# A change to a kernel

A Trainium2 kernel in raw Bass. Each change is traced through the code before it is run; then its result is given, and at the end why.

## The inputs

From the reference program:

~~~python
kernel_name = 'mk_gnn_resnorm_d2_gnn_r8_cd8d7b'
~~~

The reference program's inputs, by name, type and shape:

~~~text
x: float32 [1250, 1024]
src: int32 [40000]
dst: int32 [40000]
edge_type_2: int32 [40000]
L0_gnn_ln_weight: float32 [1024]
L0_gnn_W_rel: float32 [2, 1024, 286]
L0_gnn_W_root: float32 [1024, 286]
L0_gnn_conv_bias: float32 [286]
L0_gnn_wo_weight: float32 [286, 1024]
L1_gnn_ln_in_g: float32 [1024]
L1_gnn_ln_in_b: float32 [1024]
L1_gnn_W1: float32 [1024, 512]
L1_gnn_b1: float32 [512]
L1_gnn_W2: float32 [512, 256]
L1_gnn_b2: float32 [256]
L1_gnn_layer_Wa: float32 [3, 256, 256]
L1_gnn_layer_ba: float32 [3, 256]
L1_gnn_layer_Wb: float32 [3, 256, 256]
L1_gnn_layer_bb: float32 [3, 256]
L1_gnn_layer_ng: float32 [3, 256]
L1_gnn_layer_nb: float32 [3, 256]
L1_gnn_Wd1: float32 [256, 512]
L1_gnn_bd1: float32 [512]
L1_gnn_Wd2: float32 [512, 1024]
L1_gnn_bd2: float32 [1024]
L1_gnn_out_g: float32 [1024]
L1_gnn_out_b: float32 [1024]
~~~

## The kernel

This version passes the check below. Parts that the changes do not touch are left out, as marked.

~~~python
from contextlib import ExitStack
import concourse.bass as bass
from concourse import mybir
ALU = mybir.AluOpType
ACT = mybir.ActivationFunctionType
AX = mybir.AxisListType
F32 = mybir.dt.float32
F32R = mybir.dt.float32r
F16 = mybir.dt.float16
BF16 = mybir.dt.bfloat16
I32 = mybir.dt.int32
N, D, E = 1250, 1024, 40000
P = 125
T = N // P
PM = P // 16 * 16
KD = D // 128
R, F = 2, 286
FW = 3 * F
FH = FW // 2
FA = F // 2
YH = 2 * F + 4
FB = [128, 128, F - 256]
Q, QW = 4, D // 4
J = 4
H = 2
JH = J // H
LOW = 128
G = E // (P * J)
GP = G + 4
W = 11
NW = -(-N // W)
C = T * W
ND = N + 24
H1, HB, L = 512, 256, 3
K1, K2 = H1 // 128, HB // 128
SPAN = 16
ROUND = 1.5 * 2 ** 18
UG = KD + 1
PIECES = ((0, 1), (1, 2), (2, 4), (4, 6), (6, 8))
C0, CS = 374, 300
CH = [(0, 250), (250, 500), (750, 500)]
LAG = 3
CUT = 416
EPS0, EPS = 1e-6, 1e-5
def graph_kernel(nc, x, src, dst, typ, ln_w, w_rel, w_root, conv_b, wo, g_in, b_in, w1, b1, w2, b2,
                 wa, ba, wb, bb, ng, nb, wd1, bd1, wd2, bd2, g_out, b_out, out):
    with ExitStack() as ctx:
        top = [16512]
        def at(off, name, shape, dt):
            return nc.alloc_sbuf_tensor_at(name, shape, dt, offset=off)
        def size(shape, dt):
            n = 2 if dt in (F16, BF16) else 4
            for k in shape[1:]:
                n *= k
            return -(-n // 32) * 32
        def stack(base, items):
            got = []
            for name, shape, dt in items:
                got.append(at(base, name, shape, dt))
                base += size(shape, dt)
            return got, base
        (adj, ident, eps0, epsc, xt, bign, rs0, zero, rc), base = stack(top[0], [
            ("adj", [P, R, T, ND], F32R), ("ident", [128, 128], F32), ("eps0", [P, 1], F32),
            ("epsc", [P, 1], F32), ("xt", [P, D], F32), ("bign", [1, 2], I32), ("rs0", [P, 1], F32), ("zero", [P, 1], F32), ("rc", [P, 2, 2], F32)])
        y_base = base
        (y_hi, y_lo, y_root), base = stack(base, [
            ("y_hi", [P, T, YH], F32R), ("y_lo", [P, T, 2 * F], F32R), ("y_root", [P, T, F], F32)])
        lo_base = y_base + size([P, T, YH], F32R)
        y_f = at(lo_base, "y_f", [P, T, 2 * F], F32)
        (junk1,), end = stack(lo_base + 8 * 4 * 2 * F, [("junk1", [P, D], F32)])
        assert end <= base - size([P, T, F], F32)
        (src_i, dst_i, typ_i, e_code, e_mark, bounds, lnw8, iota_r), end = stack(base - size([P, T, F], F32), [
            (n, [G, J * P], d) for n, d in (("src_i", I32), ("dst_i", I32), ("typ_i", I32), ("e_code", F32), ("e_mark", F32))] + [
            ("bounds", [G, 2 * H], F32), ("lnw8", [KD, 128], F32), ("iota_r", [128, 128], F32)])
        assert end <= base
        (e_low, e_blk, gaps, ends), end = stack(lo_base + 4 * 4 * 2 * F, [
            ("e_low", [G, J * P], F32), ("e_blk", [G, J * P], F32), ("gaps", [1, 480], F32), ("ends", [1, 2, H * G], F32)])
        assert end <= lo_base + 8 * 4 * 2 * F
        p1 = base
        (w_all, xn, xnT, oh_low, oh_code, iota_c, iota_l, iota_i, edge, farC, codeF, lnw,
         mini, miniF, small1, signs), end1 = stack(p1, [
             ("w_all", [128, KD, FW], F32), ("xn", [P, D], F32), ("xnT", [128, KD, P], F32),
             ("oh_low", [P, 2, H, LOW, JH], BF16), ("oh_code", [P, 2, H, R * C, JH], BF16),
             ("iota_c", [P, R * C, JH], F16), ("iota_l", [P, LOW, JH], F16), ("iota_i", [128, 1], F32),
             ("edge", [P, 2, GP, J], F16), ("farC", [P, GP, J], F32),
             ("codeF", [P, GP, J], F16), ("lnw", [128, KD], F32),
             ("mini", [1, GP * H], I32), ("miniF", [1, GP * H], F32), ("small1", [P, 8], F32), ("signs", [1, 8], F32)])
        root_base = p1 - size([P, T, F], F32)
# ... lines 89 to 94 left out
        def x_of(v):
            return (xt, xn)[v]
# ... lines 97 to 103 left out
        (rT, wd1_s, wd2_s, nb_b, wb_s), end = stack(adj1, [
            ("rT", [128, K2, N], F32), ("wd1_s", [128, K2, H1], F32), ("wd2_s", [128, K1, D], F32),
            ("nb_b", [P, L, HB], F32), ("wb_s", [128, K2, HB], F32)])
        z_base = max(end, end3)
        (zT,), end = stack(z_base, [("zT", [128, K2, N], F32)])
        assert end <= adj1_end, (end, adj1_end)
        adj_x = at(top[0], "adj_x", [P, R, T, ND], F32)
        (dT, h3T, x_bo, s5, ot), end5 = stack(top[0], [
            ("dT", [128, K1, 2 * P], F32), ("h3T", [128, K2, 2 * P], F32), ("x_bo", [P, 2, D], F32),
            ("s5", [P, 2, D], F32), ("ot", [P, 2, D], F32)])
        assert end5 <= adj1
# ... lines 115 to 120 left out
        (w5, junk), end = stack(y_base + size([P, T, HB], F32) + size([128, K2, HB], F32) + size([128, K1, 2 * P], F32), [
            ("w5", [P, 2, D], F32), ("junk", [P, D], F32)])
        assert end <= end4
        (dT_odd,), end = stack(y_base + size([P, T, HB], F32) + size([128, K2, HB], F32), [("dT_odd", [128, K1, 2 * P], F32)])
# ... lines 125 to 131 left out
        pb = ctx.enter_context(nc.psum_tensor("banks", [128, 8, 512], F32))
        def sem(name):
            return ctx.enter_context(nc.semaphore(name))
# ... lines 135 to 146 left out
        lnw_ps, lnw_set, lows_ready, far_copied, far_ready, warm_set, bounds_ready, bounds_ps = (
            sem(n) for n in ("lnw_ps", "lnw_set", "lows_ready", "far_copied", "far_ready", "warm_set", "bounds_ready",
                             "bounds_ps"))
# ... lines 150 to 153 left out
        iotas, adj_zero, small_set = sem("iotas"), sem("adj_zero"), sem("small_set")
        adj_rest = sem("adj_rest")
        prep, edges_ready, edges_ps, codes_ready = (sem("prep"), sem("edges_ready"), sem("edges_ps"),
                                                    sem("codes_ready"))
        onehots, counts_mm, first_added, counts_free = (sem("onehots"), sem("counts_mm"), sem("first_added"),
                                                        sem("counts_free"))
# ... lines 160 to 162 left out
        s_codes, s_onehots, s_counts_mm, s_added = (sem("s_codes"), sem("s_onehots"),
                                                    sem("s_counts_mm"), sem("s_added"))
# ... lines 165 to 174 left out
        xh_ready, xhT_ps, hT_lo, hT_hi, r1_mm, r1_done, h_mm, h_done = (
            sem(n) for n in ("xh_ready", "xhT_ps", "hT_lo", "hT_hi", "r1_mm", "r1_done", "h_mm",
                             "h_done"))
        z_mm, z_lo, z_hi, wa_mm, r_lo, r_hi, wb_mm, z_b, z_stats, z_mv, z_sd, z_rstd = (
            sem(n) for n in ("z_mm", "z_lo", "z_hi", "wa_mm", "r_lo", "r_hi", "wb_mm", "z_b",
                             "z_stats", "z_mv", "z_sd", "z_rstd"))
        z_gain, z_bias = sem("z_gain"), sem("z_bias")
        hi_done, lo_done, adj_full = sem("hi_done"), sem("lo_done"), sem("adj_full")
        y_split, ones_set, crowd, big_ready, wide_set = (sem("y_split"), sem("ones_set"), sem("crowd"), sem("big_ready"),
                                                        sem("wide_set"))
# ... lines 185 to 188 left out
            sem(n) for n in ("o_gain", "o_res", "f_sq", "f_mv", "f_sd", "f_rstd", "f_shift", "f_done",
                             "xo_done"))
        tails_set = sem("tails_set")
        half_done, out_half = sem("half_done"), sem("out_half")
        half_mm, half_res, half_mean, half_sq, half_bias = (sem(n) for n in ("half_mm", "half_res", "half_mean", "half_sq",
                                                                            "half_bias"))
        out_done = [sem(f"out_done{u}") for u in range(2)]
        def window(b, q):
            return pb[0:P, b, q * R * C:(q + 1) * R * C].rearrange("p (r b w) -> p r b w", r=R, w=W)
        def wait_apart(eng, s, value):
            eng.wait_ge(s, 1)
            eng.wait_ge(s, value)
# ... lines 201 to 206 left out
            for r in range(R):
                eng.dma_start(w_all[:, ks, (r + 1) * F:(r + 2) * F],
                              w_rel[r, part].rearrange("(k p) f -> p k f", p=128)).then_inc(w_in[q], 16)
        def zeros(n):
            return zero[:, 0:1].rearrange("p (a b) -> p a b", a=1).broadcast_to([P, T, n])
        @block.sync
        def _(sp):
            def load_x(t, v):
                for rows in row_parts:
                    sp.dma_start(x_of(v)[rows], x_t[t][rows]).then_inc(xs_in[v], 16)
# ... lines 217 to 294 left out
        def _(pool):
            pool.iota(iota_r[:], [[1, 128]], base=0, channel_multiplier=0,
                      allow_small_or_imprecise_dtypes=True).then_inc(iotas, 1)
            pool.iota(iota_i[:], [[0, 1]], base=0, channel_multiplier=1,
                      allow_small_or_imprecise_dtypes=True).then_inc(iotas, 1)
            pool.wait_ge(small_set, 4)
            pool.iota(iota_c[:], [[16, R], [1, T], [32, W], [0, JH]], base=0, channel_multiplier=0,
                      allow_small_or_imprecise_dtypes=True).then_inc(iotas, 1)
            for c0 in (0, YH - 2):
                pool.tensor_scalar(y_hi[:, :, c0:c0 + 2], zero[:, 0:1].rearrange("p (a b) -> p a b", a=1).broadcast_to([P, T, 2]),
                                   1.0, None, ALU.add).then_inc(ones_set, 1)
            for t in range(T):
                pool.wait_ge(y_copied, 1 + t + 1)
                pool.tensor_tensor(y_lo[:, t], y_f[:, t], y_hi[:, t, 2:2 + 2 * F], ALU.subtract).then_inc(y_split, 1)
            def second_norm(t):
                pool.wait_ge(ln2_shift, t + 1)
                if t >= 2:
                    pool.wait_ge(xhT_ps, 2 * t - 2)
                pool.tensor_scalar(xh[:, t % 2], x1(t), small2[:, 2, t:t + 1], small2[:, 3, t:t + 1],
                                   ALU.mult, ALU.add).then_inc(xh_ready, 1)
            def low_part(t, made):
                pool.wait_ge(hi_done, made)
                pool.tensor_tensor(h_lo[:, t], h[:, t], h_hi[:, t], ALU.subtract).then_inc(lo_done, 1)
            def with_bd2(t):
                pool.wait_ge(xh_ready, t + 1)
                pool.tensor_tensor(x1(t), x1(t), bd2_b[:], ALU.add).then_inc(xb_done, 1)
            pool.wait_ge(adj_sum, T)
            for t in range(4):
                second_norm(t)
            pool.wait_ge(fin_in, 48)
            pool.tensor_tensor(bo_b[:], bo_b[:], bd2_b[:], ALU.subtract).then_inc(bo_less, 1)
            for c in range(T // 2):
                for t in (2 * c + 4, 2 * c + 5):
                    if t < T:
                        second_norm(t)
                for t in (2 * c, 2 * c + 1):
                    low_part(t, t + 1)
                for t in (2 * c, 2 * c + 1):
                    with_bd2(t)
            with pool.Fori(1, L) as i:
                for t in range(T):
                    low_part(t, i * T + t + 1)
            pool.wait_ge(z_mm, L * len(CH))
            pool.wait_ge(bo_less, 1)
            pool.wait_ge(xb_done, T)
            for t in range(T):
                if t >= 2:
                    pool.wait_ge(o_res, t - 1)
                pool.tensor_tensor(x_bo[:, t % 2], x1(t), bo_b[:], ALU.add).then_inc(xo_done, 1)
        @block.scalar
        def _(act):
            for s in (xnT_copied, y_copied, hT_lo, r1_done, d1_done):
                act.sem_inc(s, 1)
            def filled(r, cols, n):
                return act.activation(adj[:, r, :, cols], zeros(n), ACT.Copy)
            def squares(t, v):
                act.wait_ge(xs_in[v], 32)
                act.activation(junk1[:], x_of(v)[:], ACT.Square, accum_out=small1[:, v:v + 1]).then_inc(xn_sq, 1)
            def root_of(t, v):
                act.wait_ge(xn_sq, t + 1)
                act.activation(small1[:, 2 + v:3 + v], small1[:, v:v + 1], ACT.Sqrt, bias=eps0[:, 0:1],
                               scale=1.0 / D).then_inc(xn_sd, 1)
            def weigh(q):
                for i in range(4):
                    k = 4 * q + i
                    ins = act.activation(xnT[:, k], pb[:, 6 + q, i * P:(i + 1) * P], ACT.Copy,
                                         scale=lnw[:, k:k + 1])
                ins.then_inc(xnT_copied, 1)
            def evacuate(t, v):
                wait_apart(act, proj_mm, 1 + t * 2 + 2)
                act.wait_ge(xn_rstd, t + 1)
                root, hi = y_root[:, bass.ds(t, 1)], y_hi[:, bass.ds(t, 1)]
                root, hi = root.rearrange("p o f -> p (o f)"), hi.rearrange("p o f -> p (o f)")
                rstd = small1[:, 4 + v:5 + v]
                act.activation(root, pb[0:P, 2 + 2 * v, 0:F], ACT.Copy, scale=rstd)
                act.activation(hi[:, 2:2 + FA], pb[0:P, 2 + 2 * v, F:FH], ACT.Copy, scale=rstd)
                act.activation(hi[:, 2 + FA:2 + 2 * F], pb[0:P, 3 + 2 * v, 0:FH], ACT.Copy, scale=rstd)
                whole = y_f[:, bass.ds(t, 1)].rearrange("p o f -> p (o f)")
                act.activation(whole[:, 0:FA], pb[0:P, 2 + 2 * v, F:FH], ACT.Copy, scale=rstd)
                act.activation(whole[:, FA:2 * F], pb[0:P, 3 + 2 * v, 0:FH], ACT.Copy, scale=rstd).then_inc(y_copied, 1)
            def tile_of_1(t, v, uses, last, cleared=None):
                act.wait_ge(xnT_ps, t * 2 + 2)
                act.wait_ge(proj_mm, 1 + t * 2)
                weigh(1)
                if not last:
                    act.wait_ge(xs_in[1 - v], uses)
                    act.activation(junk1[:], x_of(1 - v)[:], ACT.Square,
                                   accum_out=small1[:, 1 - v:2 - v]).then_inc(xn_sq, 1)
                    act.wait_ge(xn_rstd, t)
                    root_of(t + 1, 1 - v)
                    act.wait_ge(xnT_ps, t * 2 + 3)
                    act.wait_ge(proj_mm, 1 + t * 2 + 1)
                    weigh(0)
                if cleared is not None:
                    filled(1 - v, bass.ds(cleared, CS), CS).then_inc(adj_rest, 1)
                evacuate(t, v)
            act.wait_ge(small_set, 1)
            act.activation(small1[:, 6:7], eps0[:, 0:1], ACT.Sqrt)
            for a, d, done in ((dst_i, dst, dst_in), (src_i, src, src_in), (typ_i, typ, typ_in)):
                act.dma_start(a[:], d.rearrange("(g e) -> g e", g=G)).then_inc(done, 16)
# ... lines 395 to 400 left out
            weigh(1)
            squares(0, 0)
            root_of(0, 0)
            act.wait_ge(small_set, 3)
            filled(0, slice(0, C0), C0).then_inc(adj_zero, 1)
            act.wait_ge(codes_ready, 1)
            act.copy(farC[:, 0:G], pb[0:P, 1, 0:J * G].rearrange("p (j g) -> p g j", j=J)).then_inc(far_copied, 1)
            act.wait_ge(xnT_ps, 3)
            act.wait_ge(proj_mm, 1 + 1)
            weigh(0)
            squares(1, 1)
            root_of(1, 1)
            evacuate(0, 0)
            with act.Fori(0, T // 2 - 2) as i:
                tile_of_1(i * 2 + 1, 1, i * 32 + 64, False, i * CS + C0)
                tile_of_1(i * 2 + 2, 0, i * 32 + 64, False, i * CS + C0)
            for t in (T - 3, T - 2):
                tile_of_1(t, t % 2, 32 * ((t + 1) // 2) + 32, False)
            tile_of_1(T - 1, 1, None, True)
            def elu_parts_of(t):
                act.wait_ge(neg_part, t + 1)
                act.activation(ybuf[:, 2], ybuf[:, 1], ACT.Exp)
                act.activation(ybuf[:, 3], ybuf[:, 0], ACT.Relu).then_inc(elu_parts, 1)
# ... lines 424 to 597 left out
        def _(pe):
            for s in (proj_mm, wo_mm, r1_mm, h_mm, d1_mm, d2_mm,):
                pe.sem_inc(s, 1)
            def turn_edges(f, a):
                for j in range(J):
                    ins = pe.transpose(pb[0:P, f, j * G:(j + 1) * G], a[:, j * P:(j + 1) * P], ident[0:G, 0:G])
                return ins
            def count(b):
                for q in range(H):
                    for j in range(JH):
                        ins = pe.matmul(pb[:, b, q * R * C:(q + 1) * R * C], oh_low[:, b, q, :, j],
                                        oh_code[:, b, q, :, j], start=(j == 0), stop=(j == JH - 1))
                return ins
            def turn(q, v):
                for i in range(4):
                    k = 4 * q + i
                    ins = pe.transpose(pb[:, 6 + q, i * P:(i + 1) * P], x_of(v)[:, k * 128:(k + 1) * 128], ident[0:P, 0:P])
                ins.then_inc(xnT_ps, 1)
            def products(u, v):
                for n in range(2):
                    ins = pe.matmul(pb[0:P, 2 + 2 * v + n, 0:FH], xnT[:, u], w_all[:, u, n * FH:(n + 1) * FH],
                                    start=(u == 0), stop=(u == KD - 1))
                if u in (3, KD - 1):
                    ins.then_inc(proj_mm, 1)
            def tile_of_1(t, v, g0, odd, rows, uses):
                def row(r):
                    pe.wait_ge(onehots, g0 + r + 1)
                    pe.wait_ge(counts_free, g0 + r + 1)
                    count((odd + r) % 2).then_inc(counts_mm, 1)
                extra = rows - KD
                for u in range(KD):
                    row(u if u <= 4 else u + extra)
                    if u == 0:
                        pe.wait_ge(xnT_copied, 1 + t * 2)
                        turn(1, v)
                        pe.wait_ge(xnT_copied, 1 + t * 2 + 1)
                        pe.wait_ge(y_copied, t)
                    if u == 4:
                        pe.wait_ge(xnT_copied, 1 + t * 2 + 2)
                        if uses is not None:
                            pe.wait_ge(xs_in[1 - v], uses)
                            turn(0, 1 - v)
                        if extra:
                            row(5)
                    products(u, v)
# ... lines 643 to 655 left out
            for u in range(KD):
# ... lines 657 to 670 left out
                    turn_edges(0, e_low)
                if u == 5:
                    pe.wait_ge(edges_ready, 1)
                    turn_edges(1, e_code).then_inc(edges_ps, 1)
                if u == KD - 1:
                    pe.wait_ge(xs_in[1], 32)
                    turn(0, 1)
                products(u, 0)
            pe.wait_ge(codes_ready, 1)
            pe.wait_ge(far_copied, 1)
            with pe.Fori(0, T // 2 - 1) as i:
                tile_of_1(i * 2 + 1, 1, i * (2 * UG), 0, UG, i * 32 + 64)
                tile_of_1(i * 2 + 2, 0, i * (2 * UG) + UG, UG % 2, UG, i * 32 + 64)
# ... lines 684 to 741 left out
            def relations(kind, a):
                for t in range(T):
                    if t >= 2:
                        pe.wait_ge(pre_elu, t - 1)
                    b = 2 * (t % 2)
                    for s in range(T):
                        if t > 0 and s == (T - 2 if t == 1 else T // 2):
                            turn_elu(t - 1)
# ... lines 750 to 765 left out
            with pe.If(big > 0):
                with pe.Fori(0, NW * G) as i:
                    pe.wait_ge(s_onehots, i + 1)
                    count(0).then_inc(s_counts_mm, 1)
                pe.wait_ge(adj_done, 1)
                relations(F32, adj_x)
            with pe.Else():
# ... lines 773 to 926 left out
                decode_2(c, 1, 1)
        @block.vector
        def _(dve):
            for s in (hT_hi, h_done, z_b, y_split, y_split, counts_free, counts_free, adj_rest, adj_rest):
                dve.sem_inc(s, 1)
            dve.memset(oh_code[:, 0], 0.0).then_inc(warm_set, 1)
            dve.memset(eps0[:], EPS0).then_inc(small_set, 1)
            dve.memset(epsc[:], EPS).then_inc(small_set, 1)
            dve.memset(zero[:], 0.0).then_inc(small_set, 1)
            dve.wait_ge(iotas, 2)
            dve.tensor_scalar(ident[:], iota_r[:], iota_i[:, 0:1], None, ALU.is_equal).then_inc(small_set, 1)
            dve.tensor_copy(iota_l[:], iota_r[0:P].rearrange("p (n o) -> p n o", o=1).broadcast_to([P, LOW, JH]))
            dve.memset(mini[:], 0)
            dve.memset(edge[:], 0.0)
            dve.memset(farC[:], 0.0).then_inc(prep, 1)
            dve.wait_ge(small_set, 4)
            dve.tensor_copy(adj[:, 1, :, 0:C0], zeros(C0)).then_inc(adj_zero, 1)
            dve.wait_ge(iotas, 3)
            dve.tensor_scalar(iota_c[:], iota_c[:], 1.0 / 32, None, ALU.mult)
            steps = [1]
            def step(ins):
                ins.then_inc(prep, 1)
                steps[0] += 1
                dve.wait_ge(prep, steps[0])
            def halves(a):
                return a[:].rearrange("g (q e) -> g q e", q=H)
            dve.wait_ge(dst_in, 16)
            dve.tensor_reduce(bounds[:, 0:H], halves(dst_i), AX.X, ALU.min)
            dve.tensor_reduce(bounds[:, H:2 * H], halves(dst_i), AX.X, ALU.max).then_inc(bounds_ready, 1)
            dve.wait_ge(src_in, 16)
            step(dve.tensor_scalar(e_blk[:], src_i[:], -float(P // 2), 1.0 / (32 * P), ALU.add, ALU.mult))
            step(dve.tensor_scalar(e_blk[:], e_blk[:], ROUND, None, ALU.add))
            step(dve.tensor_scalar(e_blk[:], e_blk[:], -ROUND, None, ALU.add))
            dve.scalar_tensor_tensor(e_low[:], e_blk[:], -float(32 * P), src_i[:], ALU.mult, ALU.add).then_inc(lows_ready, 1)
            dve.wait_ge(typ_in, 16)
            step(dve.scalar_tensor_tensor(e_mark[:], typ_i[:], 0.5, e_blk[:], ALU.mult, ALU.add))
            for q in range(H):
                part = slice(q * JH * P, (q + 1) * JH * P)
                ins = dve.scalar_tensor_tensor(e_code[:, part], dst_i[:, part], bounds[:, q:q + 1], e_mark[:, part],
                                               ALU.subtract, ALU.add)
            ins.then_inc(edges_ready, 1)
            dve.wait_ge(xn_sd, 1)
# ... lines 969 to 975 left out
            def sift(ins):
                ins.then_inc(crowd, 1)
                crowds[0] += 1
                dve.wait_ge(crowd, crowds[0])
            NG = G * H
            NS = NG - SPAN
            dve.memset(gaps[0:1, NG - 1:NG], 0.0)
            dve.tensor_tensor(gaps[0:1, 0:NG - 1], ends[0:1, 0, 1:NG], ends[0:1, 0, 0:NG - 1], ALU.subtract)
            dve.scalar_tensor_tensor(gaps[0:1, NG:NG + NS], ends[0:1, 0, SPAN:NG], -float(W), ends[0:1, 0, 0:NS], ALU.add, ALU.subtract)
            dve.scalar_tensor_tensor(gaps[0:1, 2 * NG + NS:2 * NG + NS + 3], iota_r[0:1, 7:20:6], 50.0,
                                     ends[0:1, 0, 4 * UG - 1:12 * UG:4 * UG], ALU.mult, ALU.subtract)
            sift(dve.scalar_tensor_tensor(gaps[0:1, NG + NS:2 * NG + NS], ends[0:1, 0], float(W - 1), ends[0:1, 1], ALU.add, ALU.subtract))
            sift(dve.tensor_reduce(signs[0:1, 0:1], gaps[0:1, 0:2 * NG + NS + 3], AX.X, ALU.min))
            dve.tensor_scalar(bign[0:1, 1:2], signs[0:1, 0:1], 0.0, None, ALU.is_ge)
            dve.tensor_scalar(bign[0:1, 0:1], signs[0:1, 0:1], 0.0, None, ALU.is_lt).then_inc(big_ready, 1)
            dve.wait_ge(edges_ps, 1)
# ... lines 992 to 994 left out
            def spread_out(a, g, n):
                return a[:, bass.ds(g, 1)].rearrange("p o (q j) -> p (o q) j", q=H).rearrange(
                    "p q (o j) -> p q o j", o=1).broadcast_to([P, H, n, JH])
            def both(a, n):
                return a[:].rearrange("p (o n) j -> p o n j", o=1).broadcast_to([P, H, n, JH])
            def lows(g, b):
                return dve.tensor_tensor(oh_low[:, b], both(iota_l, LOW), spread_out(edge[:, 0], g, LOW), ALU.is_equal)
            def codes(g, b, code):
                return dve.tensor_tensor(oh_code[:, b], both(iota_c, R * C), spread_out(code, g, R * C), ALU.is_equal)
            for g in range(2):
                lows(g, g)
                codes(g, g, edge[:, 1]).then_inc(onehots, 1)
            dve.wait_ge(adj_zero, 2)
            def bases(g):
                return nc.values_load_multi_w_load_instructions(
                    mini[0:1, bass.ds(g * H, H)], engines=[mybir.EngineType.DVE], min_val=0, max_val=N,
                    skip_runtime_bounds_check_because="the least dst of a half row, and every dst is a node")[1]
            def place(base, b, q, placed, done):
                if placed:
                    cols = adj[:, :, :, bass.ds(base[q], W)]
                    dve.tensor_tensor(cols, cols, window(b, q), ALU.add).then_inc(done, 1)
                else:
                    dve.sem_inc(done, 1)
            def tile_of_1(t, v, g0, odd, rows, placed):
                base = bases(g0)
                for u in range(rows):
                    if u == 5:
                        dve.wait_ge(y_copied, t)
                        dve.wait_ge(xn_sd, t + 1)
                        dve.reciprocal(small1[:, 4 + v:5 + v], small1[:, 2 + v:3 + v]).then_inc(xn_rstd, 1)
                    g, b = g0 + u, (odd + u) % 2
                    dve.wait_ge(counts_mm, g + 1)
                    dve.wait_ge(counts_free, g + 2)
                    place(base, b, 0, placed, first_added)
                    more = rows == UG or u + 2 < rows
                    if more:
                        lows(g + 2, b)
                    dve.wait_ge(first_added, g + 1)
                    place(base, b, 1, placed, counts_free)
                    if more:
                        codes(g + 2, b, edge[:, 1]).then_inc(onehots, 1)
                    if u + 1 < rows:
                        base = bases(g + 1)
            def counted(placed):
                with dve.Fori(0, T // 2 - 1) as i:
                    dve.wait_ge(adj_rest, i * 2 + 2)
                    tile_of_1(i * 2 + 1, 1, i * (2 * UG), 0, UG, placed)
                    tile_of_1(i * 2 + 2, 0, i * (2 * UG) + UG, UG % 2, UG, placed)
                tile_of_1(T - 1, 1, (T - 2) * UG, 0, G - (T - 2) * UG, placed)
            def far_counted():
                dve.wait_ge(counts_free, G + 2)
                dve.wait_ge(onehots, G)
                dve.wait_ge(far_copied, 1)
                dve.tensor_scalar(farC[:], farC[:], float(W), None, ALU.add).then_inc(far_ready, 1)
                dve.tensor_scalar(miniF[:], mini[:], -float(W), None, ALU.add).then_inc(far_ready, 1)
                dve.wait_ge(far_ready, 2)
                with dve.Fori(1, NW + 1) as w:
                    dve.tensor_scalar(farC[:], farC[:], -float(W), None, ALU.add).then_inc(s_codes, 1)
                    dve.tensor_scalar(miniF[:], miniF[:], float(W), float(N), ALU.add, ALU.min).then_inc(s_codes, 1)
                    dve.wait_ge(s_codes, w * 4 - 2)
                    dve.tensor_copy(codeF[:], farC[:]).then_inc(s_codes, 1)
                    dve.tensor_copy(mini[:], miniF[:]).then_inc(s_codes, 1)
                    with dve.Fori(0, G) as g:
                        dve.wait_ge(s_codes, w * 4)
                        lows(g, 0)
                        codes(g, 0, codeF).then_inc(s_onehots, 1)
                        dve.wait_ge(s_counts_mm, w * G - G + g + 1)
                        base = bases(g)
                        for q in range(H):
                            cols = adj_x[:, :, :, bass.ds(base[q], W)]
                            dve.tensor_tensor(cols, cols, window(0, q), ALU.add).then_inc(s_added, 1)
                            dve.wait_ge(s_added, (w * G - G + g) * H + q + 1)
            def after_counts():
                dve.memset(small1[:, 7:8], 0.0).then_inc(adj_done, 1)
# ... lines 1069 to 1175 left out
                into_encoder()
            with dve.Else():
                counted(False)
                dve.wait_ge(adj_rest, 2 * (T // 2 - 1))
                dve.memset(adj_x[:], 0.0).then_inc(wide_set, 1)
                dve.wait_ge(wide_set, 1)
                far_counted()
# ... lines 1183 to 1313 left out
_INS = ['x', 'src', 'dst', 'edge_type_2', 'L0_gnn_ln_weight', 'L0_gnn_W_rel', 'L0_gnn_W_root',
# ... lines 1315 to 1318 left out
def kernel(**inputs):
# ... lines 1320 to 1325 left out
    for name in _INS:
        a = _np.ascontiguousarray(inputs[name])
        arrays[f"in_{name}"] = a
        args.append(nc.dram_tensor(f"in_{name}", a.shape, _mybir.dt.from_np(a.dtype), kind="ExternalInput").ap())
    out = nc.dram_tensor("out_x", (N, D), F32, kind="ExternalOutput").ap()
# ... lines 1331 to 1334 left out
~~~

## The check

Each version is built for the chip and then run in the instruction-level simulator with its race detector on. The run must end, and the outputs must be finite and agree with the reference within bounds. A version can fail by a data race, a semaphore race, a deadlock, NaN or inf, wrong values, a read of memory that it has not written, or a refusal by the build. The simulator fills memory that was never written with NaN and refuses most reads of bytes that still belong to an earlier tile.

## Change 1, to the kernel above

~~~diff
--- before.py
+++ after.py
@@ -9,6 +9,7 @@
 F16 = mybir.dt.float16
 BF16 = mybir.dt.bfloat16
 I32 = mybir.dt.int32
+U8 = mybir.dt.uint8
 N, D, E = 1250, 1024, 40000
 P = 125
 T = N // P
@@ -33,7 +34,10 @@
 ND = N + 24
 H1, HB, L = 512, 256, 3
 K1, K2 = H1 // 128, HB // 128
-SPAN = 16
+SECOND = 256.0
+UNITS = float(2 ** 23)
+DONE = 2 * P
+FAR = 1e6
 ROUND = 1.5 * 2 ** 18
 UG = KD + 1
 PIECES = ((0, 1), (1, 2), (2, 4), (4, 6), (6, 8))
@@ -59,9 +63,9 @@
                 got.append(at(base, name, shape, dt))
                 base += size(shape, dt)
             return got, base
-        (adj, ident, eps0, epsc, xt, bign, rs0, zero, rc), base = stack(top[0], [
+        (adj, ident, eps0, epsc, xt, bign, rs0, zero, rc, units), base = stack(top[0], [
             ("adj", [P, R, T, ND], F32R), ("ident", [128, 128], F32), ("eps0", [P, 1], F32),
-            ("epsc", [P, 1], F32), ("xt", [P, D], F32), ("bign", [1, 2], I32), ("rs0", [P, 1], F32), ("zero", [P, 1], F32), ("rc", [P, 2, 2], F32)])
+            ("epsc", [P, 1], F32), ("xt", [P, D], F32), ("bign", [1, 2], I32), ("rs0", [P, 1], F32), ("zero", [P, 1], F32), ("rc", [P, 2, 2], F32), ("units", [P, 1], F32)])
         y_base = base
         (y_hi, y_lo, y_root), base = stack(base, [
             ("y_hi", [P, T, YH], F32R), ("y_lo", [P, T, 2 * F], F32R), ("y_root", [P, T, F], F32)])
@@ -69,20 +73,21 @@
         y_f = at(lo_base, "y_f", [P, T, 2 * F], F32)
         (junk1,), end = stack(lo_base + 8 * 4 * 2 * F, [("junk1", [P, D], F32)])
         assert end <= base - size([P, T, F], F32)
-        (src_i, dst_i, typ_i, e_code, e_mark, bounds, lnw8, iota_r), end = stack(base - size([P, T, F], F32), [
-            (n, [G, J * P], d) for n, d in (("src_i", I32), ("dst_i", I32), ("typ_i", I32), ("e_code", F32), ("e_mark", F32))] + [
-            ("bounds", [G, 2 * H], F32), ("lnw8", [KD, 128], F32), ("iota_r", [128, 128], F32)])
+        (src_i, dst_i, typ_i, e_code, e_val, bounds, fourths, tests, lnw8, iota_r), end = stack(base - size([P, T, F], F32), [
+            (n, [G, J * P], d) for n, d in (("src_i", I32), ("dst_i", I32), ("typ_i", I32), ("e_code", F32), ("e_val", F32))] + [
+            ("bounds", [G, 2 * H], F32), ("fourths", [G, 2, J], F32), ("tests", [G, 2 * J + 1], F32), ("lnw8", [KD, 128], F32), ("iota_r", [128, 128], F32)])
         assert end <= base
         (e_low, e_blk, gaps, ends), end = stack(lo_base + 4 * 4 * 2 * F, [
             ("e_low", [G, J * P], F32), ("e_blk", [G, J * P], F32), ("gaps", [1, 480], F32), ("ends", [1, 2, H * G], F32)])
         assert end <= lo_base + 8 * 4 * 2 * F
         p1 = base
-        (w_all, xn, xnT, oh_low, oh_code, iota_c, iota_l, iota_i, edge, farC, codeF, lnw,
+        (w_all, xn, xnT, oh_low, oh_code, oh_both, iota_c, iota_m, iota_l, iota_i, edge, value, farC, codeF, lnw,
          mini, miniF, small1, signs), end1 = stack(p1, [
              ("w_all", [128, KD, FW], F32), ("xn", [P, D], F32), ("xnT", [128, KD, P], F32),
-             ("oh_low", [P, 2, H, LOW, JH], BF16), ("oh_code", [P, 2, H, R * C, JH], BF16),
-             ("iota_c", [P, R * C, JH], F16), ("iota_l", [P, LOW, JH], F16), ("iota_i", [128, 1], F32),
-             ("edge", [P, 2, GP, J], F16), ("farC", [P, GP, J], F32),
+             ("oh_low", [P, 2, H, LOW, JH], BF16), ("oh_code", [P, 1, H, R * C, JH], BF16),
+             ("oh_both", [P, 2, H, C, JH], BF16),
+             ("iota_c", [P, R * C, JH], F16), ("iota_m", [P, C, JH], F16), ("iota_l", [P, LOW, JH], F16), ("iota_i", [128, 1], F32),
+             ("edge", [P, 2, GP, J], F16), ("value", [P, GP, J], F16), ("farC", [P, GP, J], F32),
              ("codeF", [P, GP, J], F16), ("lnw", [128, KD], F32),
              ("mini", [1, GP * H], I32), ("miniF", [1, GP * H], F32), ("small1", [P, 8], F32), ("signs", [1, 8], F32)])
         root_base = p1 - size([P, T, F], F32)
@@ -108,6 +113,8 @@
         (zT,), end = stack(z_base, [("zT", [128, K2, N], F32)])
         assert end <= adj1_end, (end, adj1_end)
         adj_x = at(top[0], "adj_x", [P, R, T, ND], F32)
+        cnt = at(top[0], "cnt", [P, T, ND], F32)
+        digits = at(top[0], "digits", [P, T, ND, 4], U8)
         (dT, h3T, x_bo, s5, ot), end5 = stack(top[0], [
             ("dT", [128, K1, 2 * P], F32), ("h3T", [128, K2, 2 * P], F32), ("x_bo", [P, 2, D], F32),
             ("s5", [P, 2, D], F32), ("ot", [P, 2, D], F32)])
@@ -189,11 +196,14 @@
             sem(n) for n in ("o_gain", "o_res", "f_sq", "f_mv", "f_sd", "f_rstd", "f_shift", "f_done",
                              "xo_done"))
         tails_set = sem("tails_set")
+        second_set, parted, codes_set = sem("second_set"), sem("parted"), sem("codes_set")
         half_done, out_half = sem("half_done"), sem("out_half")
         half_mm, half_res, half_mean, half_sq, half_bias = (sem(n) for n in ("half_mm", "half_res", "half_mean", "half_sq",
                                                                             "half_bias"))
         out_done = [sem(f"out_done{u}") for u in range(2)]
         def window(b, q):
+            return pb[0:P, b, q * C:(q + 1) * C].rearrange("p (b w) -> p b w", w=W)
+        def far_window(b, q):
             return pb[0:P, b, q * R * C:(q + 1) * R * C].rearrange("p (r b w) -> p r b w", r=R, w=W)
         def wait_apart(eng, s, value):
             eng.wait_ge(s, 1)
@@ -207,8 +217,8 @@
             for r in range(R):
                 eng.dma_start(w_all[:, ks, (r + 1) * F:(r + 2) * F],
                               w_rel[r, part].rearrange("(k p) f -> p k f", p=128)).then_inc(w_in[q], 16)
-        def zeros(n):
-            return zero[:, 0:1].rearrange("p (a b) -> p a b", a=1).broadcast_to([P, T, n])
+        def empty(n):
+            return units[:, 0:1].rearrange("p (a b) -> p a b", a=1).broadcast_to([P, T, n])
         @block.sync
         def _(sp):
             def load_x(t, v):
@@ -345,8 +355,14 @@
         def _(act):
             for s in (xnT_copied, y_copied, hT_lo, r1_done, d1_done):
                 act.sem_inc(s, 1)
-            def filled(r, cols, n):
-                return act.activation(adj[:, r, :, cols], zeros(n), ACT.Copy)
+            def filled(cols, n):
+                return act.activation(cnt[:, :, cols], empty(n), ACT.Copy)
+            def part(k, cols):
+                act.activation(adj[:, 1, :, cols], digits[:, :, cols, 1:2].rearrange("p t n o -> p t (n o)"),
+                               ACT.Copy).then_inc(second_set, 1)
+                act.wait_ge(second_set, k + 1)
+                act.activation(adj[:, 0, :, cols], digits[:, :, cols, 0:1].rearrange("p t n o -> p t (n o)"),
+                               ACT.Copy).then_inc(parted, 1)
             def squares(t, v):
                 act.wait_ge(xs_in[v], 32)
                 act.activation(junk1[:], x_of(v)[:], ACT.Square, accum_out=small1[:, v:v + 1]).then_inc(xn_sq, 1)
@@ -372,7 +388,7 @@
                 whole = y_f[:, bass.ds(t, 1)].rearrange("p o f -> p (o f)")
                 act.activation(whole[:, 0:FA], pb[0:P, 2 + 2 * v, F:FH], ACT.Copy, scale=rstd)
                 act.activation(whole[:, FA:2 * F], pb[0:P, 3 + 2 * v, 0:FH], ACT.Copy, scale=rstd).then_inc(y_copied, 1)
-            def tile_of_1(t, v, uses, last, cleared=None):
+            def tile_of_1(t, v, uses, last, cleared=None, complete=None):
                 act.wait_ge(xnT_ps, t * 2 + 2)
                 act.wait_ge(proj_mm, 1 + t * 2)
                 weigh(1)
@@ -386,9 +402,12 @@
                     act.wait_ge(proj_mm, 1 + t * 2 + 1)
                     weigh(0)
                 if cleared is not None:
-                    filled(1 - v, bass.ds(cleared, CS), CS).then_inc(adj_rest, 1)
+                    filled(bass.ds(cleared, CS), CS).then_inc(adj_rest, 1)
+                if complete is not None:
+                    act.wait_ge(counts_free, complete * (2 * UG) + 2 * UG + 2)
+                    part(complete, bass.ds(complete * DONE, DONE))
                 evacuate(t, v)
-            act.wait_ge(small_set, 1)
+            act.wait_ge(small_set, 3)
             act.activation(small1[:, 6:7], eps0[:, 0:1], ACT.Sqrt)
             for a, d, done in ((dst_i, dst, dst_in), (src_i, src, src_in), (typ_i, typ, typ_in)):
                 act.dma_start(a[:], d.rearrange("(g e) -> g e", g=G)).then_inc(done, 16)
@@ -401,8 +420,8 @@
             weigh(1)
             squares(0, 0)
             root_of(0, 0)
-            act.wait_ge(small_set, 3)
-            filled(0, slice(0, C0), C0).then_inc(adj_zero, 1)
+            act.wait_ge(edges_ps, 1)
+            act.copy(value[:, 0:G], pb[0:P, 4, 160:160 + J * G].rearrange("p (j g) -> p g j", j=J)).then_inc(far_copied, 1)
             act.wait_ge(codes_ready, 1)
             act.copy(farC[:, 0:G], pb[0:P, 1, 0:J * G].rearrange("p (j g) -> p g j", j=J)).then_inc(far_copied, 1)
             act.wait_ge(xnT_ps, 3)
@@ -411,12 +430,16 @@
             squares(1, 1)
             root_of(1, 1)
             evacuate(0, 0)
-            with act.Fori(0, T // 2 - 2) as i:
+            tile_of_1(1, 1, 64, False, C0)
+            tile_of_1(2, 0, 64, False)
+            with act.Fori(1, T // 2 - 2) as i:
                 tile_of_1(i * 2 + 1, 1, i * 32 + 64, False, i * CS + C0)
-                tile_of_1(i * 2 + 2, 0, i * 32 + 64, False, i * CS + C0)
-            for t in (T - 3, T - 2):
-                tile_of_1(t, t % 2, 32 * ((t + 1) // 2) + 32, False)
-            tile_of_1(T - 1, 1, None, True)
+                tile_of_1(i * 2 + 2, 0, i * 32 + 64, False, None, i - 1)
+            tile_of_1(T - 3, 1, 32 * (T // 2 - 1) + 32, False)
+            tile_of_1(T - 2, 0, 32 * (T // 2 - 1) + 32, False, None, T // 2 - 3)
+            tile_of_1(T - 1, 1, None, True, None, T // 2 - 2)
+            act.wait_ge(counts_free, G + 2)
+            part(T // 2 - 1, slice(N - DONE, N))
             def elu_parts_of(t):
                 act.wait_ge(neg_part, t + 1)
                 act.activation(ybuf[:, 2], ybuf[:, 1], ACT.Exp)
@@ -598,11 +621,17 @@
         def _(pe):
             for s in (proj_mm, wo_mm, r1_mm, h_mm, d1_mm, d2_mm,):
                 pe.sem_inc(s, 1)
-            def turn_edges(f, a):
+            def turn_edges(f, a, c0=0):
                 for j in range(J):
-                    ins = pe.transpose(pb[0:P, f, j * G:(j + 1) * G], a[:, j * P:(j + 1) * P], ident[0:G, 0:G])
+                    ins = pe.transpose(pb[0:P, f, c0 + j * G:c0 + (j + 1) * G], a[:, j * P:(j + 1) * P], ident[0:G, 0:G])
                 return ins
             def count(b):
+                for q in range(H):
+                    for j in range(JH):
+                        ins = pe.matmul(pb[:, b, q * C:(q + 1) * C], oh_low[:, b, q, :, j],
+                                        oh_both[:, b, q, :, j], start=(j == 0), stop=(j == JH - 1))
+                return ins
+            def far_count(b):
                 for q in range(H):
                     for j in range(JH):
                         ins = pe.matmul(pb[:, b, q * R * C:(q + 1) * R * C], oh_low[:, b, q, :, j],
@@ -671,13 +700,15 @@
                     turn_edges(0, e_low)
                 if u == 5:
                     pe.wait_ge(edges_ready, 1)
+                    pe.wait_ge(prep, 9)
+                    turn_edges(4, e_val, 160)
                     turn_edges(1, e_code).then_inc(edges_ps, 1)
                 if u == KD - 1:
                     pe.wait_ge(xs_in[1], 32)
                     turn(0, 1)
                 products(u, 0)
             pe.wait_ge(codes_ready, 1)
-            pe.wait_ge(far_copied, 1)
+            pe.wait_ge(far_copied, 2)
             with pe.Fori(0, T // 2 - 1) as i:
                 tile_of_1(i * 2 + 1, 1, i * (2 * UG), 0, UG, i * 32 + 64)
                 tile_of_1(i * 2 + 2, 0, i * (2 * UG) + UG, UG % 2, UG, i * 32 + 64)
@@ -743,6 +774,8 @@
                 for t in range(T):
                     if t >= 2:
                         pe.wait_ge(pre_elu, t - 1)
+                    if t % 2 == 0:
+                        pe.wait_ge(parted, t // 2 + 1)
                     b = 2 * (t % 2)
                     for s in range(T):
                         if t > 0 and s == (T - 2 if t == 1 else T // 2):
@@ -766,7 +799,7 @@
             with pe.If(big > 0):
                 with pe.Fori(0, NW * G) as i:
                     pe.wait_ge(s_onehots, i + 1)
-                    count(0).then_inc(s_counts_mm, 1)
+                    far_count(0).then_inc(s_counts_mm, 1)
                 pe.wait_ge(adj_done, 1)
                 relations(F32, adj_x)
             with pe.Else():
@@ -927,42 +960,54 @@
                 decode_2(c, 1, 1)
         @block.vector
         def _(dve):
-            for s in (hT_hi, h_done, z_b, y_split, y_split, counts_free, counts_free, adj_rest, adj_rest):
+            for s in (hT_hi, h_done, z_b, y_split, y_split, counts_free, counts_free, adj_rest):
                 dve.sem_inc(s, 1)
             dve.memset(oh_code[:, 0], 0.0).then_inc(warm_set, 1)
             dve.memset(eps0[:], EPS0).then_inc(small_set, 1)
             dve.memset(epsc[:], EPS).then_inc(small_set, 1)
+            dve.memset(units[:], UNITS)
             dve.memset(zero[:], 0.0).then_inc(small_set, 1)
             dve.wait_ge(iotas, 2)
             dve.tensor_scalar(ident[:], iota_r[:], iota_i[:, 0:1], None, ALU.is_equal).then_inc(small_set, 1)
             dve.tensor_copy(iota_l[:], iota_r[0:P].rearrange("p (n o) -> p n o", o=1).broadcast_to([P, LOW, JH]))
             dve.memset(mini[:], 0)
             dve.memset(edge[:], 0.0)
+            dve.memset(value[:], 0.0)
             dve.memset(farC[:], 0.0).then_inc(prep, 1)
             dve.wait_ge(small_set, 4)
-            dve.tensor_copy(adj[:, 1, :, 0:C0], zeros(C0)).then_inc(adj_zero, 1)
+            dve.memset(cnt[:, :, 0:C0], UNITS).then_inc(adj_zero, 1)
             dve.wait_ge(iotas, 3)
+            dve.tensor_scalar(iota_m[:], iota_c[:, 0:C], 1.0 / 32, None, ALU.mult).then_inc(iotas, 1)
+            dve.wait_ge(iotas, 4)
             dve.tensor_scalar(iota_c[:], iota_c[:], 1.0 / 32, None, ALU.mult)
             steps = [1]
             def step(ins):
                 ins.then_inc(prep, 1)
                 steps[0] += 1
                 dve.wait_ge(prep, steps[0])
-            def halves(a):
-                return a[:].rearrange("g (q e) -> g q e", q=H)
+            dst_4 = dst_i[:].rearrange("g (j e) -> g j e", j=J)
+            low_4, high_4 = fourths[:, 0], fourths[:, 1]
             dve.wait_ge(dst_in, 16)
-            dve.tensor_reduce(bounds[:, 0:H], halves(dst_i), AX.X, ALU.min)
-            dve.tensor_reduce(bounds[:, H:2 * H], halves(dst_i), AX.X, ALU.max).then_inc(bounds_ready, 1)
+            dve.tensor_reduce(low_4, dst_4, AX.X, ALU.min)
+            step(dve.tensor_reduce(high_4, dst_4, AX.X, ALU.max))
+            dve.tensor_tensor(bounds[:, 0:H], low_4[:, 0:J:2], low_4[:, 1:J:2], ALU.min)
+            dve.tensor_tensor(tests[:, 0:J], high_4, low_4, ALU.subtract)
+            dve.tensor_tensor(tests[:, J + H:2 * J], high_4[:, 0:J:2], high_4[:, 1:J:2], ALU.max)
+            step(dve.scalar_tensor_tensor(tests[:, J:J + H], low_4[:, 1:J:2], 1.0, high_4[:, 0:J:2], ALU.add, ALU.subtract))
+            step(dve.tensor_reduce(tests[:, 2 * J:2 * J + 1], tests[:, 0:J + H], AX.X, ALU.min))
+            step(dve.tensor_scalar(tests[:, 2 * J:2 * J + 1], tests[:, 2 * J:2 * J + 1], 1.0, FAR, ALU.is_lt, ALU.mult))
+            dve.tensor_scalar(bounds[:, H:2 * H], tests[:, J + H:2 * J], tests[:, 2 * J:2 * J + 1], None,
+                              ALU.add).then_inc(bounds_ready, 1)
             dve.wait_ge(src_in, 16)
             step(dve.tensor_scalar(e_blk[:], src_i[:], -float(P // 2), 1.0 / (32 * P), ALU.add, ALU.mult))
             step(dve.tensor_scalar(e_blk[:], e_blk[:], ROUND, None, ALU.add))
             step(dve.tensor_scalar(e_blk[:], e_blk[:], -ROUND, None, ALU.add))
             dve.scalar_tensor_tensor(e_low[:], e_blk[:], -float(32 * P), src_i[:], ALU.mult, ALU.add).then_inc(lows_ready, 1)
             dve.wait_ge(typ_in, 16)
-            step(dve.scalar_tensor_tensor(e_mark[:], typ_i[:], 0.5, e_blk[:], ALU.mult, ALU.add))
+            dve.tensor_scalar(e_val[:], typ_i[:], SECOND - 1.0, 1.0, ALU.mult, ALU.add)
             for q in range(H):
                 part = slice(q * JH * P, (q + 1) * JH * P)
-                ins = dve.scalar_tensor_tensor(e_code[:, part], dst_i[:, part], bounds[:, q:q + 1], e_mark[:, part],
+                ins = dve.scalar_tensor_tensor(e_code[:, part], dst_i[:, part], bounds[:, q:q + 1], e_blk[:, part],
                                                ALU.subtract, ALU.add)
             ins.then_inc(edges_ready, 1)
             dve.wait_ge(xn_sd, 1)
@@ -978,14 +1023,14 @@
                 crowds[0] += 1
                 dve.wait_ge(crowd, crowds[0])
             NG = G * H
-            NS = NG - SPAN
             dve.memset(gaps[0:1, NG - 1:NG], 0.0)
-            dve.tensor_tensor(gaps[0:1, 0:NG - 1], ends[0:1, 0, 1:NG], ends[0:1, 0, 0:NG - 1], ALU.subtract)
-            dve.scalar_tensor_tensor(gaps[0:1, NG:NG + NS], ends[0:1, 0, SPAN:NG], -float(W), ends[0:1, 0, 0:NS], ALU.add, ALU.subtract)
-            dve.scalar_tensor_tensor(gaps[0:1, 2 * NG + NS:2 * NG + NS + 3], iota_r[0:1, 7:20:6], 50.0,
+            dve.tensor_tensor(gaps[0:1, 0:NG - 1], ends[0:1, 0, 1:NG], ends[0:1, 1, 0:NG - 1], ALU.subtract)
+            dve.scalar_tensor_tensor(gaps[0:1, 2 * NG:2 * NG + 3], iota_r[0:1, 7:20:6], 50.0,
                                      ends[0:1, 0, 4 * UG - 1:12 * UG:4 * UG], ALU.mult, ALU.subtract)
-            sift(dve.scalar_tensor_tensor(gaps[0:1, NG + NS:2 * NG + NS], ends[0:1, 0], float(W - 1), ends[0:1, 1], ALU.add, ALU.subtract))
-            sift(dve.tensor_reduce(signs[0:1, 0:1], gaps[0:1, 0:2 * NG + NS + 3], AX.X, ALU.min))
+            dve.scalar_tensor_tensor(gaps[0:1, 2 * NG + 3:2 * NG + 7], iota_r[0:1, 5:21:5], -50.0,
+                                     ends[0:1, 0, 4 * UG:16 * UG + 1:4 * UG], ALU.mult, ALU.add)
+            sift(dve.scalar_tensor_tensor(gaps[0:1, NG:2 * NG], ends[0:1, 0], float(W - 1), ends[0:1, 1], ALU.add, ALU.subtract))
+            sift(dve.tensor_reduce(signs[0:1, 0:1], gaps[0:1, 0:2 * NG + 7], AX.X, ALU.min))
             dve.tensor_scalar(bign[0:1, 1:2], signs[0:1, 0:1], 0.0, None, ALU.is_ge)
             dve.tensor_scalar(bign[0:1, 0:1], signs[0:1, 0:1], 0.0, None, ALU.is_lt).then_inc(big_ready, 1)
             dve.wait_ge(edges_ps, 1)
@@ -999,19 +1044,26 @@
                 return a[:].rearrange("p (o n) j -> p o n j", o=1).broadcast_to([P, H, n, JH])
             def lows(g, b):
                 return dve.tensor_tensor(oh_low[:, b], both(iota_l, LOW), spread_out(edge[:, 0], g, LOW), ALU.is_equal)
-            def codes(g, b, code):
-                return dve.tensor_tensor(oh_code[:, b], both(iota_c, R * C), spread_out(code, g, R * C), ALU.is_equal)
+            def far_codes(g, b):
+                return dve.tensor_tensor(oh_code[:, b], both(iota_c, R * C), spread_out(codeF, g, R * C), ALU.is_equal)
+            def codes(g, b):
+                return dve.tensor_tensor(oh_both[:, b], both(iota_m, C), spread_out(edge[:, 1], g, C), ALU.is_equal)
+            def weighed_codes(g, b):
+                dve.wait_ge(codes_set, g + 1)
+                return dve.tensor_tensor(oh_both[:, b], oh_both[:, b], spread_out(value, g, C), ALU.mult)
+            dve.wait_ge(far_copied, 1)
             for g in range(2):
+                codes(g, g).then_inc(codes_set, 1)
                 lows(g, g)
-                codes(g, g, edge[:, 1]).then_inc(onehots, 1)
-            dve.wait_ge(adj_zero, 2)
+                weighed_codes(g, g).then_inc(onehots, 1)
+            dve.wait_ge(adj_zero, 1)
             def bases(g):
                 return nc.values_load_multi_w_load_instructions(
                     mini[0:1, bass.ds(g * H, H)], engines=[mybir.EngineType.DVE], min_val=0, max_val=N,
                     skip_runtime_bounds_check_because="the least dst of a half row, and every dst is a node")[1]
             def place(base, b, q, placed, done):
                 if placed:
-                    cols = adj[:, :, :, bass.ds(base[q], W)]
+                    cols = cnt[:, :, bass.ds(base[q], W)]
                     dve.tensor_tensor(cols, cols, window(b, q), ALU.add).then_inc(done, 1)
                 else:
                     dve.sem_inc(done, 1)
@@ -1028,25 +1080,28 @@
                     place(base, b, 0, placed, first_added)
                     more = rows == UG or u + 2 < rows
                     if more:
+                        codes(g + 2, b).then_inc(codes_set, 1)
                         lows(g + 2, b)
                     dve.wait_ge(first_added, g + 1)
                     place(base, b, 1, placed, counts_free)
                     if more:
-                        codes(g + 2, b, edge[:, 1]).then_inc(onehots, 1)
+                        weighed_codes(g + 2, b).then_inc(onehots, 1)
                     if u + 1 < rows:
                         base = bases(g + 1)
             def counted(placed):
                 with dve.Fori(0, T // 2 - 1) as i:
-                    dve.wait_ge(adj_rest, i * 2 + 2)
+                    dve.wait_ge(adj_rest, i + 1)
                     tile_of_1(i * 2 + 1, 1, i * (2 * UG), 0, UG, placed)
                     tile_of_1(i * 2 + 2, 0, i * (2 * UG) + UG, UG % 2, UG, placed)
                 tile_of_1(T - 1, 1, (T - 2) * UG, 0, G - (T - 2) * UG, placed)
             def far_counted():
                 dve.wait_ge(counts_free, G + 2)
                 dve.wait_ge(onehots, G)
-                dve.wait_ge(far_copied, 1)
-                dve.tensor_scalar(farC[:], farC[:], float(W), None, ALU.add).then_inc(far_ready, 1)
-                dve.tensor_scalar(miniF[:], mini[:], -float(W), None, ALU.add).then_inc(far_ready, 1)
+                dve.wait_ge(far_copied, 2)
+                dve.tensor_scalar(miniF[:], mini[:], -float(W), None, ALU.add)
+                dve.tensor_scalar(value[:], value[:], 1.0, 0.5, ALU.is_gt, ALU.mult).then_inc(far_ready, 1)
+                dve.wait_ge(far_ready, 1)
+                dve.scalar_tensor_tensor(farC[:], farC[:], float(W), value[:], ALU.add, ALU.add).then_inc(far_ready, 1)
                 dve.wait_ge(far_ready, 2)
                 with dve.Fori(1, NW + 1) as w:
                     dve.tensor_scalar(farC[:], farC[:], -float(W), None, ALU.add).then_inc(s_codes, 1)
@@ -1057,12 +1112,12 @@
                     with dve.Fori(0, G) as g:
                         dve.wait_ge(s_codes, w * 4)
                         lows(g, 0)
-                        codes(g, 0, codeF).then_inc(s_onehots, 1)
+                        far_codes(g, 0).then_inc(s_onehots, 1)
                         dve.wait_ge(s_counts_mm, w * G - G + g + 1)
                         base = bases(g)
                         for q in range(H):
                             cols = adj_x[:, :, :, bass.ds(base[q], W)]
-                            dve.tensor_tensor(cols, cols, window(0, q), ALU.add).then_inc(s_added, 1)
+                            dve.tensor_tensor(cols, cols, far_window(0, q), ALU.add).then_inc(s_added, 1)
                             dve.wait_ge(s_added, (w * G - G + g) * H + q + 1)
             def after_counts():
                 dve.memset(small1[:, 7:8], 0.0).then_inc(adj_done, 1)
@@ -1176,7 +1231,8 @@
                 into_encoder()
             with dve.Else():
                 counted(False)
-                dve.wait_ge(adj_rest, 2 * (T // 2 - 1))
+                dve.wait_ge(adj_rest, T // 2 - 1)
+                dve.wait_ge(parted, T // 2)
                 dve.memset(adj_x[:], 0.0).then_inc(wide_set, 1)
                 dve.wait_ge(wide_set, 1)
                 far_counted()
~~~

### Trace

1. Hunks in order.
   - Constants: `U8`, `SECOND`, `UNITS`, `DONE`, `FAR` in; `SPAN` out.
   - Allocations: `units`, `e_val` (for `e_mark`), `fourths`, `tests`, `oh_code` halved, `oh_both`, `iota_m`, `value`; `cnt` and `digits` overlay `adj[:, 0]`.
   - Semaphores `second_set`, `parted`, `codes_set`; `window` takes C columns, `far_window` R*C; `zeros` becomes `empty`.
   - Scalar: `filled` on `cnt`, `part`, `complete`, unrolled tiles, the `value` copy from bank 4, `far_copied` to 2.
   - Tensor: `count` on `oh_both`, `far_count`, e_val turned into bank 4 behind `prep` 9, `parted` waits.
   - Vector: seeds, `cnt` memset, `iota_m`, fourths tests, gap tests, two-step codes, far path, wide clear behind `parted`.

2. Space, because the top is near. From 16512: adj 101920, ident 512, eps 64, xt 4096, bign/rs0/zero/rc/units 160, giving 123264. y_hi 23040, y_lo 22880, y_root 11456: p1 = 180640. Then w_all 27456, xn 4096, xnT 4000, oh_low 2048, oh_code 1760, oh_both 1760, iota_c 896, iota_m 448, iota_l 512, iota_i 32, edge 1344, value 672, farC 1344, codeF 672, lnw 32, mini 672, miniF 672, small1 32, signs 32: 229120. The Trainium skill's SBUF page gives 224 KiB active, 229376, so at most 256 bytes remain. The y_root overlay holds 10080+32+32+64+512+512 = 11232, under 11456. The stacks whose lines are left out cannot be totalled.

3. Does the encoding hold? `UNITS` is 2^23, so a float 2^23+n has n in its low mantissa bits: byte 0 counts type 0, byte 1 counts type 1 (weight `SECOND` = 256). 256 is exact in fp16 and bf16; sums reach at most 65535, exact beside 2^23. A digit overflows at 256 duplicates. `tests[:, 0:J]` demands at least two nodes in each quarter of 125 edges and the `J:J + H` terms demand order within a half; the gap test demands low(next) >= max(previous). One node then spans at most parts of two quarters, below 256. A failing input gets `FAR` added to its maximum, fails the width test and takes the far path. The digits stay exact.

4. Gap indices. NG = 160. Filled: 0..158, 159 by memset, 160..319, 320..322, 323..326; reduced 0:327. `4 * UG:16 * UG + 1:4 * UG` is 36, 72, 108, 144, four values, against `iota_r[5:21:5]` = 5, 10, 15, 20. So half row 36 (row 18) starts at 250 or later, and row 72 at 1000 or later. With the order test no later window can start lower.

5. Could `part` read columns still being added to? `act.wait_ge(counts_free, complete * (2 * UG) + 2 * UG + 2)`: complete 0 gives 20, seeds 2 plus rows 0..17; complete 3 gives 74, rows 0..71; the last waits for 82, all 80 rows. Columns are 0..249 through 1000..1249. Step 4 keeps later windows out.

6. Are those columns filled? The DVE memset covers 0..373; ACT fills 374.., 674.., 974.. in tiles 1, 3 and 5, ending at 1274. `adj_rest` is seeded 1 and reaches 4; DVE waits i+1 for i = 0..3. Part 1 (250..499) waits for 38, which follows DVE's `adj_rest` 2; part 2 follows 3; part 3 follows 4. The low-bound tests keep rows of i = 0 at start 350 or less, ending at 360, clear of the fill at 374.

7. Deadlock through these waits? ACT tile 4 waits for rows 0..17. DVE's tile 2 at u = 5 needs `y_copied` 2 and `xn_sd` 3, both given by ACT tile 1 or before. PE has already passed row counts of tiles 1 to 3, because ACT waited for `proj_mm` of tile 4. At tile 9, 74 needs DVE tiles up to 8, all fed earlier. The final 82 needs tile 9's rows, whose u = 5 waits on `y_copied` 9 and `xn_sd` 10, both given; it comes after `evacuate(9)`. Each wait is fed by earlier work.

8. Unrolled `uses`: tiles 1 and 2 took 64 at i = 0; tiles 7 and 8 took 160; now 32*4+32 = 160. These match.

9. `prep` 9: who raises it to nine? The farC memset gives 1, high_4 2, the order term 3, reduce 4, FAR 5, e_blk 6, 7, 8. The e_mark step is gone. Lines 969 to 975 are left out and must read the bounds into `ends`; the printed `gaps` line reads `ends` with no wait of its own, which fits one more step there: 9. It would also be exactly the read of bank 4 that the new transpose must stay behind. DVE reaches it through `xn_sd` 1, which ACT gives before its `edges_ps` wait. Its unseen part cannot be settled, but nothing printed contradicts it.

10. Bank 4, columns 160..479, is inside one bank. The next PE writer there is tile 1 (`2 + 2 * v`, v = 1). `pe.wait_ge(far_copied, 2)` orders it behind ACT's copy of `value`. Meanwhile tile 0 uses banks 2 and 3 and `turn(0, 1)` bank 6. `e_val` is written before the instruction that raises `edges_ready`, on the same FIFO engine. No collision is seen.

11. Two-step codes. `codes(g + 2, b)` now precedes `first_added`. Does PE still read `oh_both[:, b]`? `dve.wait_ge(counts_mm, g + 1)` says count g is finished. `weighed_codes` waits `codes_set` g+3: two initial increments plus one per earlier row, plus this one, equals g+3. Then `onehots`. For g0 = 9 odd is 1, so b = g%2. `value` is written before `far_copied` 1, which DVE waits for; its pad is zeroed before.

12. `iota_m` reads `iota_c[:, 0:C]`, the r = 0 part in (b, w) order, matching `window`'s `(b w)`. `iotas` 4 orders the in-place scaling after it, and DVE has waited for pool's 3 first, so no other increment meets the 4.

13. In-place conversion: byte 1 is read into `adj[:, 1]`, then `second_set` k+1, then byte 0 is overwritten in `adj[:, 0]` at the same element positions. k goes 0..4 in order, one increment each. The input is uint8 at stride 4, byte aligned; the SBUF page allows a 1-byte dtype to start anywhere. The rearrange `(n o)` merges a size-1 dim; whether the builder folds it is not stated, and a failure there would be at build.

14. `units` has no increment of its own. Is it written before `filled`? The memset of `zero` after it raises `small_set` to 3, ACT waits 3 first, and the VectorE queue is strict FIFO by the Trainium skill's PSUM page. Ordered.

15. Consumers: `relations` at t = 0, 2, .. waits `parted` 1, 2, .., two tiles of 125 columns each, covering `DONE`. In the far path ACT's parts still run on `sem_inc` counts; DVE waits `parted` 5 before `adj_x` is cleared, so no part touches a cleared byte. `value` becomes 0.5 for type 1, and `farC + W + value` restores the old code. `oh_code[:, 0]` is the only half the printed lines use. `far_ready` goes 1 then 2.

16. Operands: the bf16 by fp16 multiply, a [G, 1] pointer scalar and stepped `fourths` slices are all in SBUF, within VectorE's reach. Left-out lines that might still use `zeros` or `oh_code[:, 1]` cannot be judged.

17. Weighing: no printed line yields a fault. The riskiest new access is `part`'s in-place read of `cnt` beside DVE adds; it is closed by the `counts_free` wait with the `-50.0` gap test. Residual doubt: the unseen ninth `prep` increment, the size-1 rearrange and the margin of at most 256 bytes. The forecast is a pass.

Verdict before the run: it passes the check (chance of passing: 77 in 100).

### Result

The version read memory that it had not written, or went out of bounds.

~~~text
RuntimeError: Attempt to read data for sbuf tensor digits_126 (id: 83) accessed memory that's potentially conflicting with
  - cnt_125 (line 54, 
~~~

## Trying a fix

The message, cut after "line 54,", says that a read through `digits_126` met bytes held by `cnt_125`. Both are placed at `top[0]`, so they share every byte, but only `cnt` is written: by the DVE memset to `UNITS`, by `filled` and by the adds in `place`. The first `part(0, ...)` waits for `counts_free` 20 and then reads `digits[:, :, cols, 1:2]`, a separate allocation never written. The waits order this read after the writes, yet the simulator still counts the bytes as `cnt`'s. The change's line `digits = at(top[0], "digits", ...)` sets it off. The repair must read bytes through the tensor that wrote them. A uint8 view of `cnt` serves both reads in `part` with the same addresses and leaves their order alone.

~~~diff
--- before.py
+++ after.py
@@ -115,5 +115,5 @@
         adj_x = at(top[0], "adj_x", [P, R, T, ND], F32)
         cnt = at(top[0], "cnt", [P, T, ND], F32)
-        digits = at(top[0], "digits", [P, T, ND, 4], U8)
+        digits = cnt[:].bitcast(U8).rearrange("p t (n o) -> p t n o", o=4)
         (dT, h3T, x_bo, s5, ot), end5 = stack(top[0], [
             ("dT", [128, K1, 2 * P], F32), ("h3T", [128, K2, 2 * P], F32), ("x_bo", [P, 2, D], F32),
~~~

With no `digits` allocation, both reads in `part` name `cnt`, whose every column is filled before its part runs, so the refusal should go. No byte, count or wait changes. The main risk is the view: `bitcast` must multiply the last dimension by four when going from float32 to uint8, and slices with a register offset must keep the step of 4. A later read of `adj` beyond column 1249, in a left-out line, could be a second fault. Chance of passing: 70 in 100.

The patched version passed the check.

The run confirms that a uint8 view of `cnt` builds and that its bytes give right values; the patched version was not run on a chip. The patch only quiets the check: addresses, instructions and waits stay as they were. It gives up nothing of the change, and no other printed place reads through a name that nothing writes. "never written" holds for the printed lines and is likely for those left out.

## Why change 1 failed

The rule comes from the stated check and is borne out by the runs: this simulator ties bytes to the tensor that wrote them, and no wait changes that. Before the change there was no `digits` tensor, and `filled` and `place` wrote these bytes under the name `adj`.

Only the checker objects, as far as the code shows: the addresses are identical, and the printed `counts_free` wait orders the adds before the read. A run of the failing version on a chip: not run.

The trace in hindsight. Step 13 went wrong. It treated "byte 1 is read into `adj[:, 1]`" as a read of `cnt`, and checked the order of the two copies, the stride, the alignment and the size-1 merge, but not which tensor the bytes belong to. The line `digits = at(top[0], "digits", ...)`, beside the absence of any printed write to `digits`, set against the check's sentence on bytes of an earlier tile, pointed to the refusal before the run. Step 1 noted that both overlay `adj[:, 0]`, but no later step asked who writes `digits`.

Step 13's doubt about a size-1 merge, `(n o)`, is not what was reported; the patched version keeps it. Step 17 ranked `part`'s read as the riskiest access and closed it by `counts_free`, which orders the accesses but does not settle ownership. Its sentence "no printed line yields a fault" is false for the same reason.

Step 9's ninth `prep` increment and step 2's margin of at most 256 bytes also stand unchanged in the patched version, which passed.

To carry over. When a change reinterprets bytes by allocating a second tensor at the same offset, check that something writes them under the name that is read; this simulator ties bytes to the tensor that wrote them, while a bitcast view of the written tensor passed.
